# A change to a kernel

A Trainium2 kernel in raw Bass for eight cores. Each change is traced through the code before it is run; then its result is given, and at the end why.

## The inputs

From the reference program:

~~~python
kernel_name = 'mk_early_fusion_d1_tok_img1024_r4_94bd29'
~~~

The reference program's inputs, by name, type and shape, before any split over the cores:

~~~text
x: float32 [32, 3, 96, 96]
txt: float32 [32, 32, 256]
L0_tok_W: float32 [256, 768]
L0_tok_b: float32 [256]
L0_tok_pos_embd: float32 [1, 36, 256]
L0_attn_Wqkv: float32 [768, 256]
L0_attn_Wg: float32 [16, 256]
L0_attn_bg: float32 [16]
L0_attn_Wb: float32 [16, 256]
L0_attn_bb: float32 [16]
L0_attn_Wout: float32 [256, 256]
L0_ffn_router_w: float32 [256, 8]
L0_ffn_w1: float32 [8, 256, 256]
L0_ffn_w2: float32 [8, 256, 256]
L0_ffn_shared_gate_up: float32 [256, 512]
L0_ffn_shared_down: float32 [256, 256]
L0_ffn_shared_gate_w: float32 [256, 1]
~~~

## The kernel

This version passes the check below. Parts that the changes do not touch are left out, as marked.

~~~python
from contextlib import ExitStack
import concourse.bass as bass
from concourse import mybir
F32 = mybir.dt.float32
I32 = mybir.dt.int32
U32 = mybir.dt.uint32
ALU = mybir.AluOpType
ACT = mybir.ActivationFunctionType
AX = mybir.AxisListType
P = 128
CORES = 8
B_ALL = 32
# ... lines 13 to 15 left out
H, DH = 16, 16
# ... lines 17 to 19 left out
KP = PD // P
# ... lines 21 to 24 left out
STEPS = (PATCHES, TXT)
TILES = len(STEPS)
TOK = tuple(B * s for s in STEPS)
TOK_MAX = max(TOK)
PARTS = tuple(-(-t // P) for t in TOK)
DIMS = DH // KD
SUB = tuple(t // n for t, n in zip(TOK, PARTS))
C = 4
HALVES = 2
ROWS = DH // HALVES
# ... lines 35 to 38 left out
TURNS = ROWS // QUADS
CHUNKS = tuple(s // C for s in STEPS)
# ... lines 41 to 45 left out
KEYS_END, QUERIES_END = (NEWTON, NEWTON + ROOT_STEPS), (NEWTON + ROOT_STEPS,) * TILES
RSTD_BANK, GATE_BANK, PAIR_BANK, QK_BANK = (4, 6), (7, 7), (0, 0), (5, 7)
PAIRS_AT = (0, CHUNKS[0] * KK)
NORMS_AT = ((0, STEPS[0]), (2 * STEPS[0], 2 * STEPS[0] + STEPS[1]))
NORMS = 2 * sum(STEPS)
FIRST_NORMS = STEPS[0]
# ... lines 52 to 60 left out
PIECE = KP // PIECES
UNITS = E + 2
UP_BANKS = 3
# ... lines 64 to 70 left out
LAST_BANKS = (1, 2, 3, 4)
GROUPS = (((0, 3), (3, 6), (6, 9)), ((0, 3), (3, 8)))
DVE_SOLVES = ((0, 0), (0, 1), (1, 0))
POOL_SOLVES = ((0, 2), (1, 1))
CELL_BANK = {(0, 0): 6, (0, 1): 1, (0, 2): 2, (1, 0): 5, (1, 1): 7}
CELL_GROUPS = tuple(CELL_BANK)
CELL_MOST = 512 // (2 * C * DH)
CELLS_AT = {(0, 2): (0, 1), (0, 5): (0, 2), (0, 8): (1, 0)}
LANE_DIMS = (((0, 6), (6, DIMS)), ((0, DIMS),))
LANES_DONE = tuple(sum(len(p) for p in LANE_DIMS[:i + 1]) for i in range(TILES))
KEY_BANK, QUERY_BANK, VALUE_BANK = ((1, 2), (3,)), ((1, 2), (1,)), 3
def group_no(i, grp):
    return sum(len(g) for g in GROUPS[:i]) + grp
def cell_end(i, grp):
    a, b = GROUPS[i][grp]
    return min(b, a + CELL_MOST)
def largest_group(solves):
    return max(GROUPS[i][grp][1] - GROUPS[i][grp][0] for i, grp in solves)
def group_of(i, c):
    return next(n for n, (a, b) in enumerate(GROUPS[i]) if a <= c < b)
# ... lines 91 to 102 left out
POOL_CLEARED = 1 + 2 * TILES
# ... lines 104 to 106 left out
def fused_block(nc, patches, txt, consts, w_patch, w_qkvg, w_out, w_router, w_up, w_down, w_shared_up,
                w_shared_down, outs):
    with ExitStack() as ctx:
        def sb(name, shape, dt=F32):
            return ctx.enter_context(nc.sbuf_tensor(name, shape, dt))
        def per_tile(name, shape_of, dt=F32):
            return [sb(f"{name}{i}", shape_of(i), dt) for i in range(TILES)]
# ... lines 114 to 143 left out
        def heads(n, i, order="p (b k t) -> p b k t"):
            at = KD * (n * TOK[i] + (5 * TOK[0] if i else 0))
            return heads_room[:, at:at + KD * TOK[i]].rearrange(order, b=B, k=KD)
        q_s, k_s, q_sq, k_sq = ([heads(n, i) for i in range(TILES)] for n in range(4))
        v_s = [heads(4, i, "p (k b t) -> p k b t") for i in range(TILES)]
# ... lines 149 to 153 left out
        kin, qin = (per_tile(n, lambda i: [P, DH, STEPS[i]]) for n in ("kin", "qin"))
        vin = per_tile("vin", lambda i: [P, STEPS[i], ROWS])
        n2, inv, newt = (sb(n, [P, NORMS]) for n in ("n2", "inv", "newt"))
        bits = sb("bits", [P, FIRST_NORMS], I32)
        key_norms = [inv[:, NORMS_AT[i][0]:NORMS_AT[i][0] + STEPS[i]] for i in range(TILES)]
        query_norms = [inv[:, NORMS_AT[i][1]:NORMS_AT[i][1] + STEPS[i]] for i in range(TILES)]
# ... lines 160 to 165 left out
        A = per_tile("A", lambda i: [P, CHUNKS[i], C, C])
        X = per_tile("X", lambda i: [P, CHUNKS[i], C, ROWS + DH])
        dve_room = sb("dve_room", [P, largest_group(DVE_SOLVES), C - 1, ROWS + DH])
        pool_room = sb("pool_room", [P, largest_group(POOL_SOLVES), C - 1, ROWS + DH])
        kend = per_tile("kend", lambda i: [P, CHUNKS[i], DH, C])
        qdec = per_tile("qdec", lambda i: [P, CHUNKS[i], DH, C])
        PQ = per_tile("PQ", lambda i: [P, CHUNKS[i], C, C])
        S = sb("S", [P, sum(CHUNKS), ROWS, DH])
        prod = sb("prod", [P, ROWS, C, DH + 1])
        W = per_tile("W", lambda i: [P, CHUNKS[i], ROWS, C])
        terms = sb("terms", [P, ROWS, DH, C + 1])
        read = sb("read", [P, max(CHUNKS), DH + C, ROWS, C])
        def read_slots(i, c):
            flat = read[:, c].rearrange("p x r k -> p (x r k)")
            if c < SUM_END[i]:
                return flat.rearrange("p (x r k) -> p x r k", r=ROWS, k=C)
            return flat.rearrange("p (r k x) -> p x r k", r=ROWS, k=C)
        o_lane = per_tile("o_lane", lambda i: [P, ROWS, STEPS[i]])
# ... lines 184 to 201 left out
        hs = [room[:, 0:(E + 1) * KD * TOK[i]].rearrange("p (e k t) -> p e k t", e=E + 1, k=KD)
              for i, room in enumerate((heads_room, patch_room))]
# ... lines 204 to 206 left out
        bank = [ctx.enter_context(nc.psum_tensor(f"bank{n}", [P, 512], F32)) for n in range(8)]
        VAR, RSTD, LOGITS = TOK_MAX, 256, 400
# ... lines 209 to 214 left out
        def cell_operands(i, grp):
            a, b = GROUPS[i][grp][0], cell_end(i, grp)
            at = (b - a) * C * DH
            keys, ends = (bank[CELL_BANK[i, grp]][:, n * at:(n + 1) * at] for n in range(2))
            return (keys.rearrange("p (n c j) -> p n c j", c=C, j=DH), ends.rearrange("p (n j c) -> p n j c", j=DH, c=C))
        def bank_room(n, first):
            chunks, left = largest_group(DVE_SOLVES), C - 1
            flat = bank[n][:, first:first + chunks * left * (ROWS + DH)]
            return flat.rearrange("p (n s x) -> p n s x", n=chunks, s=left)
        solve_room = (dve_room, bank_room(4, 0), bank_room(0, 128))
        pairs_kept = bank[0][:, 352:352 + CHUNKS[1] * C * C].rearrange("p (n c s) -> p n c s", c=C, s=C)
# ... lines 226 to 240 left out
        out_stored = [sem(f"out_stored{i}") for i in range(TILES)]
# ... lines 242 to 247 left out
        (act_sq, act_rstd, act_k, act_q, act_v, k_in, v_in, q_in, act_ksq, act_qsq, act_lane_rstd, act_guard, act_cells, act_root, act_tanh, act_gate, act_neg,
         act_decay, act_sums, act_turned, act_t9, act_hs, act_h1, act_wmean, act_centred, act_pairs) = (
            sem(n) for n in ("act_sq", "act_rstd", "act_k", "act_q", "act_v", "k_in", "v_in", "q_in", "act_ksq", "act_qsq", "act_lane_rstd",
                             "act_guard", "act_cells", "act_root", "act_tanh", "act_gate", "act_neg", "act_decay", "act_sums", "act_turned", "act_t9",
                             "act_hs", "act_h1", "act_wmean", "act_centred", "act_pairs"))
        (pool_const, pool_rstd, pool_kkp, pool_qkp, pool_gam, pool_beta, pool_xv, pool_xk, pool_solve, pool_X,
         pool_kend, pool_gq, pool_qdec, pool_read, pool_hw) = (
            sem(n) for n in ("pool_const", "pool_rstd", "pool_kkp", "pool_qkp", "pool_gam", "pool_beta", "pool_xv",
                             "pool_xk", "pool_solve", "pool_X", "pool_kend", "pool_gq", "pool_qdec", "pool_read",
                             "pool_hw"))
        (dve_const, dve_h, dve_xc, dve_vare, dve_x2, dve_kkp, dve_n2, dve_z, dve_newton, dve_beta, dve_gi, dve_bgi,
         dve_first, dve_A, dve_xk, dve_solve, dve_X, dve_PQ, dve_prod, dve_w, dve_terms, dve_S, dve_o,
         dve_h1, dve_lg, dve_z9, dve_route, dve_comb, dve_hprod, dve_hw, dve_out, dve_scaled, dve_acc) = (
            sem(n) for n in ("dve_const", "dve_h", "dve_xc", "dve_vare", "dve_x2", "dve_kkp", "dve_n2", "dve_z",
                             "dve_newton", "dve_beta", "dve_gi", "dve_bgi", "dve_first", "dve_A", "dve_xk", "dve_solve",
                             "dve_X", "dve_PQ", "dve_prod", "dve_w", "dve_terms", "dve_S", "dve_o",
                             "dve_h1", "dve_lg", "dve_z9", "dve_route", "dve_comb", "dve_hprod", "dve_hw",
                             "dve_out", "dve_scaled", "dve_acc"))
# ... lines 266 to 272 stand in the diff
                eng.wait_ge(dve_first, i + 1)
                eng.tensor_tensor(X[i][:, a:b, :, ROWS:], kin[i].rearrange("p j (n c) -> p n c j", c=C)[:, a:b],
                                  first_k[i][:, a:b].unsqueeze(3).to_broadcast([P, b - a, C, DH]), ALU.mult)\
                   .then_inc(keys_done, 1)
            def product(s):
                left = C - 1 - s
                if s == 0:
                    eng.wait_ge(dve_A, (i + 1) * (C - 1))
                    eng.wait_ge(keys_done, at + 1)
                    eng.wait_ge(pool_xv, group_no(i, grp) + 1)
# ... lines 283 to 296 stand in the diff
        def key_products(eng, i, done):
            eng.wait_ge(act_k, i + 1)
            k = k_s[i].rearrange("p b k (n c) -> p (b k) n c", c=C)
            out = kk_prod[i][:].rearrange("p b k n s -> p (b k) n s")
            for c in range(1, C):
                at = c * (c - 1) // 2
                eng.tensor_tensor(out[:, :, :, at:at + c],
                                  k[:, :, :, c:c + 1].to_broadcast([P, B * KD, CHUNKS[i], c]), k[:, :, :, 0:c],
                                  ALU.mult).then_inc(done, 1)
        @block.sync
        def _(sp):
            for n in range(PIECES):
                at = slice(n * PIECE, (n + 1) * PIECE)
                sp.dma_start(xin[:, at], patches[:, at]).then_inc(ld_patch[n], 16)
# ... lines 311 to 313 left out
            sp.wait_ge(pe_qk, TILES)
# ... lines 315 to 322 left out
            sp.wait_ge(pe_v, TILES)
            sp.wait_ge(comb_stored, 16)
            sp.dma_start(wq_room[:, 0:(E + 1) * TOK[0]], comb_d.rearrange("t e -> (t e)").unsqueeze(0)
                         .to_broadcast([P, (E + 1) * TOK[0]])).then_inc(comb_in, 16)
            for i in range(TILES):
# ... lines 328 to 332 left out
            for i in range(TILES):
                sp.wait_ge(out_stored[i], 16)
        @block.tensor
        def _(pe):
            def matmuls(dst, pairs, done=None):
                for n, (l, r) in enumerate(pairs):
                    mm = pe.matmul(dst, l, r, start=(n == 0), stop=(n == len(pairs) - 1))
                if done is not None:
                    mm.then_inc(done, 1)
# ... lines 342 to 347 left out
            def attended_means(i):
                matmuls(bank[4][:, 0:TOK[i]],
                        [(mean_w[:], h[i][:, d, :]) for d in range(KD)]
                        + [(wo_mean[:, n:n + 1].to_broadcast([P, P]), o_heads[i][:, n]) for n in range(TURNS)], pe_mean)
# ... lines 352 to 358 left out
            def deviations(i):
                s = SUB[i]
                pe.wait_ge(pool_rstd, norm_no(1, i) + 1)
                for part in range(PARTS[i]):
                    matmuls(stats(1, i)[:, RSTD + part * s:RSTD + (part + 1) * s],
                            [(rstd[i][:, part:part + 1].to_broadcast([s, P]), ident[0:s, 0:s])],
                            pe_rstd if part == PARTS[i] - 1 else None)
            def by_lane(dst, pairs_of, done):
                for b in range(B):
                    matmuls(dst[b * QUAD:(b + 1) * QUAD], pairs_of(b), done if b == B - 1 else None)
            def lane_deviations(i):
                t, s = STEPS[i], SUB[i]
                def of(col):
                    def pairs(b):
                        part, first = divmod(b * t, s)
                        return [(col[:, part:part + 1].to_broadcast([s, QUAD]), ident[0:s, first:first + t])]
                    return pairs
# ... lines 376 to 405 left out
            def head_sums(dst, of, done):
                by_lane(dst, lambda b: [(heads_of, of(b, blk)) for blk in range(KD)], done)
            def key_lanes(i, part):
# ... lines 409 to 411 left out
                elif i == 0:
                    pe.wait_ge(act_ksq, 1)
                else:
                    pe.wait_ge(act_k, TILES)
                    pe.wait_ge(v_in, TILES)
                dims_by_lane(i, part, KEY_BANK, k_s[i], pe_klanes)
            def query_lanes(i, part):
                if i == 0 and part == 0:
                    pe.wait_ge(act_qsq, TILES)
                elif i == 0:
                    pe.wait_ge(act_ksq, TILES)
                else:
                    pe.wait_ge(act_q, TILES)
                    pe.wait_ge(q_in, 1)
                dims_by_lane(i, part, QUERY_BANK, q_s[i], pe_qlanes)
            def dims_by_lane(i, part, banks, of, done):
# ... lines 428 to 433 left out
                mm.then_inc(done, 1)
# ... lines 435 to 442 left out
            def key_products(i):
                pe.wait_ge((dve_kkp, pool_kkp)[i], C - 1)
                if i == 1:
                    pe.wait_ge(dve_A, C - 1)
# ... lines 447 to 450 left out
            def other_norms(i, m, done=None):
                pe.wait_ge((act_ksq, act_qsq)[m], i + 1)
                if i == 0:
                    pe.wait_ge(act_guard, 1)
                at = NORMS_AT[i][m] - FIRST_NORMS
                head_sums(bank[NORM_BANK[1]][:, at:at + STEPS[i]], lambda b, blk: (k_sq, q_sq)[m][i][:, b, blk], done)
            def query_products(i):
                pe.wait_ge(pool_qkp, (i + 1) * C)
                if i == 0:
                    pe.wait_ge(dve_vare, TILES)
                else:
                    pe.wait_ge(dve_z, TILES)
                head_sums(qk_sums(i), lambda b, blk: qk_prod[i][:, b, blk].rearrange("p n s -> p (n s)"), pe_qk)
            def output_sums(i, n):
# ... lines 465 to 468 left out
                elif i:
                    pe.wait_ge(dve_h1, i)
                matmuls(bank[4][:, 0:(b - a) * ROWS * C].rearrange("p (n x) -> p n x", n=b - a),
                        [(ident, read[:, a:b, x].rearrange("p n r c -> p n (r c)")) for x in range(DH + C)],
# ... lines 473 to 491 left out
            def router(i):
# ... lines 493 to 498 left out
                for part in range(PARTS[i]):
                    at = LOGITS + part * 16
                    matmuls(bank[LOGITS_BANK[i]][0:s, at:at + E + 1],
                            [(x2[i][:, d, part * s:(part + 1) * s], wr[:, d, :]) for d in range(KD)],
                            pe_router if part == PARTS[i] - 1 else None)
            def up(i, u, dst, x):
# ... lines 505 to 509 left out
                for f in range(KD):
                    cols = slice(f * P, (f + 1) * P)
                    shared = slice((u - E) * F + f * P, (u - E) * F + (f + 1) * P)
                    matmuls(dst[:, f * t:(f + 1) * t],
                            [(wu[:, u, d, cols] if u < E else wsu[:, d, shared], x[:, d, :]) for d in range(KD)],
# ... lines 515 to 530 left out
            def down(n):
                e, t = FIRST_DOWN[n], TOK[0]
                if n == 0:
                    pe.wait_ge(ld_down, 16)
                    pe.wait_ge(dve_PQ, TILES * C)
# ... lines 536 to 540 left out
                for blk in range(KD):
                    cols = slice(blk * P, (blk + 1) * P)
                    for f in range(KD):
                        mm = pe.matmul(bank[5 + blk][:, 0:t], wd[:, e, f, cols] if e < E else wsd[:, f, cols],
# ... lines 545 to 547 left out
            def last_up(n):
                u = LAST_UP[n]
                if n < len(LAST_BANKS):
                    if LAST_BANKS[n] == 4:
                        pe.wait_ge(dve_h1, TILES)
# ... lines 553 to 555 left out
                else:
# ... lines 557 to 559 left out
                    elif old == E + 1:
                        pe.wait_ge(dve_hprod, TILES)
                    else:
                        pe.wait_ge(act_hs, E + 2 + LAST_HIDDEN.index(old))
                if u < EARLY[1]:
                    pe.wait_ge(dve_xc, norm_no(1, 1) + 1)
                else:
                    pe.wait_ge(dve_x2, TILES)
                up(1, u, bank[LAST_BANKS[n % len(LAST_BANKS)]], xc[1] if u < EARLY[1] else x2[1])
            def last_down(n):
# ... lines 570 to 574 left out
                if e == E:
                    pe.wait_ge(dve_hprod, TILES)
                else:
                    pe.wait_ge(act_hs, E + 2 + LAST_HIDDEN.index(e))
# ... lines 579 to 622 left out
            other_norms(0, 1)
# ... lines 624 to 627 left out
            other_norms(1, 0)
            other_norms(1, 1, pe_n2)
# ... lines 630 to 653 left out
            for u in range(EARLY[0], UNITS):
                first_up(u)
                if u in SUMS_AT:
                    output_sums(1, SUMS_AT.index(u))
# ... lines 658 to 682 left out
        def _(act):
            act.preload_act_table_set("silu_and_others")
            for n in range(PIECES):
                at = slice(n * PIECE, min((n + 1) * PIECE, KP - 1))
                act.dma_start(wp[:, at], w_patch[:, at]).then_inc(ld_wpatch[n], 16)
# ... lines 688 to 697 left out
            def lane_deviations(i):
# ... lines 699 to 703 left out
                act.activation(copies, sums[:, t:2 * t].unsqueeze(1).to_broadcast([P, i + 1, t]), ACT.Copy,
                               scale=EPS_N2).then_inc(act_guard, 1)
# ... lines 706 to 708 left out
            def projected(dst, at, i, ready, done):
                act.wait_ge(ready, i + 1)
                act.activation(dst[i].rearrange("p b k t -> p k b t"), by_batch(at, i), ACT.Copy).then_inc(done, 1)
# ... lines 712 to 722 left out
            def lanes(dst, i, part, banks, ready, done):
                act.wait_ge(ready, (i and LANES_DONE[i - 1]) + part + 1)
                by_dim = dst[i][:].rearrange("p (k j) t -> p k j t", k=KD)
                act.activation(by_dim[:, :, slice(*LANE_DIMS[i][part])], lane_block(banks[i][part], i, part), ACT.Copy)\
                   .then_inc(done, 1)
# ... lines 728 to 739 left out
                    act.activation(gate_t[i][:, m], gate_z[i][:, m], ACT.Tanh, scale=0.5, bias=half_gate[:, m:m + 1])\
                       .then_inc(act_tanh, 1)
                act.wait_ge(act_tanh, 2 * (i + 1))
                act.activation(gate[i][:], gate_t[i][:], ACT.Copy, scale=0.5, bias=0.5).then_inc(act_gate, 1)
            def decay(i, c):
                g = CHUNK0[i] + c
                if g == sum(CHUNKS) - 1:
                    return
                act.wait_ge(dve_S, g + 1)
                act.wait_ge(pool_gam, (i + 1) * C)
                act.activation(terms[:, :, :, C], S[:, g], ACT.Copy, scale=gam[i][:, c, C - 1, 0:1])\
                   .then_inc(act_decay, 1)
            def negated_values(i, c):
# ... lines 753 to 759 stand in the diff
                    act.wait_ge(dve_w, g)
                act.activation(prod[:, :, :, DH], X[i][:, c, :, 0:ROWS].rearrange("p c r -> p r c"), ACT.Copy,
                               scale=-1.0).then_inc(act_neg, 1)
# ... lines 763 to 770 stand in the diff
                if grp or i:
                    act.wait_ge(dve_PQ, (i + 1) * C)
                    act.wait_ge(q_in, LANES_DONE[1])
                if (i, grp) == (1, 1):
                    act.wait_ge(dve_lg, 1)
                act.activation(ends, kend[i][:, a:b], ACT.Copy).then_inc(act_cells, 1)
                act.activation(keys, X[i][:, a:b, :, ROWS:], ACT.Copy).then_inc(act_cells, 1)
            def sums(i, n):
                a, b = SUMS[i][n]
                act.wait_ge(pe_sums, SUM0[i] + n + 1)
                act.activation(o_lane[i][:, :, a * C:b * C].rearrange("p r (n c) -> p n r c", c=C),
                               bank[4][:, 0:(b - a) * ROWS * C].rearrange("p (n r c) -> p n r c", r=ROWS, c=C),
                               ACT.Copy).then_inc(act_sums, 1)
            def pairs():
                act.wait_ge(dve_A, TILES * (C - 1))
                for s in range(C - 1):
                    act.activation(pairs_kept[:, :, s + 1:C, s], A[1][:, :, s + 1:C, s], ACT.Copy).then_inc(act_pairs, 1)
# ... lines 788 to 809 left out
            def last_hidden(e):
                n = LAST_UP.index(e)
# ... lines 812 to 817 left out
                act.activation(hs[1][:, e], src, ACT.Silu).then_inc(act_hs, 1)
            def last_tokens_turned():
                act.wait_ge(pe_h1, 1)
                act.activation(out_s[1][:], bank[7][0:TOK[1], 0:D], ACT.Copy).then_inc(act_h1, 1)
            def route_tanh(i):
                act.wait_ge(dve_z9, 2 * (i + 1))
                act.activation(t9[i][:], z9[i][:], ACT.Tanh, scale=0.5).then_inc(act_t9, 1)
            squares(0, 0)
            squares(0, 1)
            keys(0)
            lane_deviations(0)
            gates(0)
            key_lanes(0, 0)
            key_lanes(0, 1)
# ... lines 832 to 841 stand in the diff
                    lambda: query_lanes(1, 0)]
            for c in range(CHUNKS[0]):
                if c:
                    negated_values(0, c)
                    decay(0, c)
                if c == 1:
                    act.preload_act_table_set("sqrt_and_others")
                    roots()
                    act.preload_act_table_set("silu_and_others")
                for _ in range(LANES_PLAN[c]):
                    late.pop(0)()
                if (0, c) in CELLS_AT:
                    cells(*CELLS_AT[0, c])
                if c == SUMS[0][0][1]:
                    pairs()
# ... lines 857 to 863 left out
            behind = {1: [lambda: deviations(0)],
                      2: [lambda: route_tanh(0), lambda: hidden(1), lambda: hidden(2), lambda: cells(1, 1), lambda: hidden(3),
# ... lines 866 to 885 left out
        def _(pool):
            pool.memset(minus_half[:], -0.5).then_inc(pool_const, 1)
            for i in range(TILES):
# ... lines 889 to 896 left out
            def query_products(i):
# ... lines 898 to 901 left out
                for c in range(C):
                    at = c * (c + 1) // 2
                    pool.tensor_tensor(out[:, :, :, at:at + c + 1],
                                       q[:, :, :, c:c + 1].to_broadcast([P, B * KD, CHUNKS[i], c + 1]),
                                       k[:, :, :, 0:c + 1], ALU.mult).then_inc(pool_qkp, 1)
            def by_chunk(ap):
                return ap.rearrange("p j (n c) -> p n c j", c=C)
            def wide(ap, width):
                return ap.unsqueeze(3).to_broadcast([*ap.shape, width])
            def by_dim(ap):
                return ap.rearrange("p j (n c) -> p n j c", c=C)
            def over_dims(ap):
                return ap.unsqueeze(2).to_broadcast([P, ap.shape[1], DH, C])
            def decays(i):
# ... lines 916 to 922 left out
                for c in range(1, C):
                    pool.wait_ge(pool_gam, i * C + c)
                    pool.tensor_tensor(gam[i][:, :, c, 0:c + 1], gam[i][:, :, c - 1, 0:c + 1],
                                       alpha[:, :, c:c + 1].to_broadcast([P, n, c + 1]), ALU.mult).then_inc(pool_gam, 1)
            def value_weights(i):
                pool.wait_ge(act_gate, i + 1)
                pool.tensor_tensor(beta_v[i][:], gate[i][:, 1], rstd_l[i][:], ALU.mult).then_inc(pool_beta, 1)
            def values(i, grp):
                a, b = GROUPS[i][grp]
                pool.wait_ge(v_in, i + 1)
                pool.wait_ge(pool_beta, i + 1)
                pool.tensor_tensor(X[i][:, a:b, :, 0:ROWS], vin[i][:].rearrange("p (n c) r -> p n c r", c=C)[:, a:b],
                                   wide(beta_v[i][:].rearrange("p (n c) -> p n c", c=C)[:, a:b], ROWS), ALU.mult)\
                    .then_inc(pool_xv, 1)
            def last_keys(i, grp):
                a, b = GROUPS[i][grp]
                pool.wait_ge(k_in, LANES_DONE[i])
                pool.wait_ge(dve_gi, i + 1)
                pool.tensor_tensor(kend[i][:, a:b], by_dim(kin[i])[:, a:b], over_dims(gi[i][:, a:b, C - 1]), ALU.mult).then_inc(pool_kend, 1)
            def query_decays(i):
                inv_q = query_norms[i].rearrange("p (n c) -> p n c", c=C)
                pool.wait_ge(dve_newton, QUERIES_END[i])
                pool.tensor_tensor(first_q[i][:], gam[i][:, :, :, 0], inv_q, ALU.mult).then_inc(pool_gq, 1)
                pool.wait_ge(dve_gi, i + 1)
                pool.tensor_tensor(gq[i][:], gi[i][:], wide(inv_q, C), ALU.mult).then_inc(pool_gq, 1)
            def queries(i, grp):
                a, b = GROUPS[i][grp]
                pool.wait_ge(q_in, LANES_DONE[i])
                pool.wait_ge(pool_gq, 2 * i + 1)
                pool.tensor_tensor(qdec[i][:, a:b], by_dim(qin[i])[:, a:b], over_dims(first_q[i][:, a:b]), ALU.mult).then_inc(pool_qdec, 1)
            def read_out(i, c):
                g = CHUNK0[i] + c
                grp = group_of(i, c)
                if i:
                    if c < SUM_END[0]:
                        pool.wait_ge(pe_sums, next(n + 1 for n, (a, b) in enumerate(SUMS[0]) if a <= c < b))
                    else:
                        pool.wait_ge(dve_o, c - SUM_END[0] + 1)
                if g == 0:
                    pool.memset(read_slots(0, 0)[:, 0:DH], 0.0).then_inc(pool_read, 1)
                else:
                    pool.wait_ge(dve_S, g + 1)
                    if c == GROUPS[i][grp][0] or g == 1:
                        pool.wait_ge(pool_qdec, group_no(i, grp) + 1)
                    shape = [P, DH, ROWS, C]
                    pool.tensor_tensor(read_slots(i, c)[:, 0:DH],
                                       S[:, g].rearrange("p r j -> p j r").unsqueeze(3).to_broadcast(shape),
                                       qdec[i][:, c].unsqueeze(2).to_broadcast(shape), ALU.mult).then_inc(pool_read, 1)
                pool.wait_ge(dve_w, g + 1)
                if c == 0:
                    pool.wait_ge(dve_PQ, (i + 1) * C)
                shape = [P, C, ROWS, C]
                pool.tensor_tensor(read_slots(i, c)[:, DH:DH + C],
                                   W[i][:, c].rearrange("p r s -> p s r").unsqueeze(3).to_broadcast(shape),
                                   PQ[i][:, c].unsqueeze(2).to_broadcast(shape), ALU.mult).then_inc(pool_read, 1)
            def weighted(e):
                pool.wait_ge(act_hs, e + 1)
                pool.wait_ge(comb_in, 16)
                pool.tensor_tensor(hs[0][:, e], hs[0][:, e], cb[:, e].unsqueeze(1).to_broadcast([P, KD, TOK[0]]),
# ... lines 982 to 988 stand in the diff
            last_keys(0, 0)
            values(0, 0)
            key_products(pool, 1, pool_kkp)
            query_products(0)
            values(0, 1)
            last_keys(0, 1)
            values(0, 2)
            last_keys(0, 2)
            query_products(1)
            decays(1)
            value_weights(1)
            solve = solving(0, 2)
            for part in solve[:POOL_AHEAD]:
# ... lines 1002 to 1004 left out
            last_solve = solving(1, 1)
# ... lines 1006 to 1022 left out
        def _(dve):
# ... lines 1024 to 1026 left out
            dve.tensor_scalar(half_gate[:], cst[:, C_GATE:C_GATE + 2], 0.5, None, ALU.mult)\
               .then_inc(dve_const, 1)
            dve.tensor_copy(dims_of[:].rearrange("p j (h g) -> p j h g", g=HALVES),
                            ident.rearrange("p (h j) -> p j h", j=DIMS).unsqueeze(3)
                            .to_broadcast([P, DIMS, H, HALVES])).then_inc(dve_const, 1)
            def patch_tokens():
                pos = cst[:, C_POS:C_HEADS].rearrange("p (k t) -> p k t", k=KD)
                for blk in range(KD):
                    dve.wait_ge(pe_patch, blk + 1)
                    ins = dve.scalar_tensor_tensor(
# ... lines 1037 to 1039 left out
                        pos[:, blk].unsqueeze(1).to_broadcast([P, B, PATCHES]), ALU.add, ALU.add)
                ins.then_inc(dve_h, 1)
            def centred(i):
                t = TOK[i]
                dve.wait_ge(pe_mean, i + 1)
                dve.tensor_tensor(xc[i][:], h[i][:],
                                  stats(0, i)[:, 0:t].unsqueeze(1).to_broadcast([P, KD, t]), ALU.subtract)\
# ... lines 1047 to 1051 left out
            def normalised(i):
                t = TOK[i]
                dve.wait_ge(pe_rstd, i + 1)
                dve.tensor_tensor(x2[i][:], xc[i][:],
                                  stats(1, i)[:, RSTD:RSTD + t].unsqueeze(1).to_broadcast([P, KD, t]), ALU.mult)\
                   .then_inc(dve_x2, 1)
            def gate_logits(i):
                t = STEPS[i]
                dve.wait_ge(pe_gate, i + 1)
                dve.wait_ge(act_lane_rstd, i + 1)
                dve.tensor_tensor(gate_z[i][:], bank[GATE_BANK[i]][:, 0:2 * t].rearrange("p (m t) -> p m t", m=2),
                                  rstd_l[i][:].unsqueeze(1).to_broadcast([P, 2, t]), ALU.mult).then_inc(dve_z, 1)
            def guarded(turn):
                width = (FIRST_NORMS, NORMS - FIRST_NORMS)[turn]
                at = turn * FIRST_NORMS
                dve.wait_ge(pe_n2, turn + 1)
                dve.wait_ge(act_guard, turn + 1)
                dve.tensor_tensor(n2[:, at:at + width], bank[NORM_BANK[turn]][:, 0:width], guard_l[:, 0:width], ALU.max)\
                   .then_inc(dve_n2, 1)
            def newton(squares, guess, half_step):
                return [lambda: dve.tensor_tensor(half_step, guess, guess, ALU.mult),
                        lambda: dve.scalar_tensor_tensor(half_step, half_step, -0.5, squares, ALU.mult, ALU.mult),
                        lambda: dve.scalar_tensor_tensor(guess, half_step, 1.5, guess, ALU.add, ALU.mult)]
            def first_inverse_norms():
                squares, guess, half_step = (ap[:, 0:FIRST_NORMS] for ap in (n2, inv, newt))
                def step(k, run):
                    def part():
                        if k:
                            dve.wait_ge(dve_newton, k)
                        else:
                            dve.wait_ge(dve_n2, 1)
                        run().then_inc(dve_newton, 1)
                    return part
                runs = [lambda: dve.tensor_scalar(bits[:], squares.bitcast(I32), 1, None, ALU.logical_shift_right),
                        lambda: dve.tensor_scalar(guess.bitcast(I32), bits[:], -1, MAGIC, ALU.mult, ALU.add),
                        *newton(squares, guess, half_step) * 3]
                return [step(k, run) for k, run in enumerate(runs)]
            def other_inverse_norms():
                squares, guess, half_step = (ap[:, FIRST_NORMS:NORMS] for ap in (n2, inv, newt))
                def step(k, run):
                    def part():
                        if k == 0:
                            dve.wait_ge(dve_n2, 2)
                        elif k == 1:
                            dve.wait_ge(act_root, 1)
                        else:
                            dve.wait_ge(dve_newton, NEWTON + k)
                        run().then_inc(dve_newton, 1)
                    return part
                runs = [lambda: dve.reciprocal(half_step, squares), *newton(squares, guess, half_step)]
                return [step(k, run) for k, run in enumerate(runs)]
            def by_chunk(ap):
                return ap.rearrange("p j (n c) -> p n c j", c=C)
            def couplings(i):
# ... lines 1106 to 1108 left out
                def betas():
                    dve.wait_ge(dve_newton, KEYS_END[i])
                    dve.wait_ge(act_gate, i + 1)
                    dve.tensor_tensor(beta_i[i][:], gate[i][:, 1].rearrange("p (n c) -> p n c", c=C), inv_k,
                                      ALU.mult).then_inc(dve_beta, 1)
                def decays():
                    dve.wait_ge(pool_gam, (i + 1) * C)
                    dve.tensor_tensor(gi[i][:], gam[i][:, :, :, 1:C + 1],
                                      inv_k.unsqueeze(2).to_broadcast([P, n, C, C]), ALU.mult).then_inc(dve_gi, 1)
                def first():
                    dve.wait_ge(dve_beta, i + 1)
                    dve.tensor_tensor(first_k[i][:], gam[i][:, :, :, 0], beta_i[i][:], ALU.mult).then_inc(dve_first, 1)
                def weighted_decays():
                    dve.wait_ge(dve_gi, i + 1)
                    dve.tensor_tensor(bgi[i][:], gi[i][:], beta_i[i][:].unsqueeze(3).to_broadcast([P, n, C, C]),
                                      ALU.mult).then_inc(dve_bgi, 1)
                def with_products():
                    dve.wait_ge(dve_bgi, i + 1)
                    dve.wait_ge(pe_kk, i + 1)
                    for c in range(1, C):
                        at = c * (c - 1) // 2
                        dve.tensor_tensor(A[i][:, :, c, 0:c], kk[:, :, at:at + c], bgi[i][:, :, c, 0:c], ALU.mult)\
                           .then_inc(dve_A, 1)
                return [betas, decays, first, weighted_decays, with_products]
            def query_couplings(i):
                qk = qk_sums(i).rearrange("p (n s) -> p n s", s=QK)
                def couple(c):
                    at = c * (c + 1) // 2
# ... lines 1137 to 1139 left out
                        dve.wait_ge(pool_gq, 2 * (i + 1))
                    dve.tensor_tensor(PQ[i][:, :, 0:c + 1, c], qk[:, :, at:at + c + 1], gq[i][:, :, c, 0:c + 1],
                                      ALU.mult).then_inc(dve_PQ, 1)
                return [lambda c=c: couple(c) for c in range(C)]
            def outputs(i, c):
                dve.wait_ge(pool_read, READS * (CHUNK0[i] + c + 1))
                dve.tensor_reduce(o_lane[i][:, :, c * C:(c + 1) * C], read_slots(i, c).rearrange("p x r k -> p r k x"), AX.X,
                                  ALU.add).then_inc(dve_o, 1)
            def chunk(i, c, fill):
                g = CHUNK0[i] + c
                shape = [P, ROWS, C, DH]
                grp = group_of(i, c)
                first = c == GROUPS[i][grp][0]
# ... lines 1153 to 1159 stand in the diff
                keys, ends = X[i][:, c, :, ROWS:], kend[i][:, c]
                n, cells_done = c - GROUPS[i][grp][0], 2 * CELL_GROUPS.index((i, grp))
                in_bank = n < CELL_MOST
                if in_bank:
                    keys, ends = (ap[:, n] for ap in cell_operands(i, grp))
                    if n == 0 and g:
                        dve.wait_ge(act_cells, cells_done + 2)
                if g == 0:
                    dve.tensor_copy(W[i][:, c], values).then_inc(dve_w, 1)
                    fill()
                    fill()
                else:
                    dve.tensor_tensor(prod[:, :, :, 0:DH], S[:, g].unsqueeze(2).to_broadcast(shape),
                                      keys.unsqueeze(1).to_broadcast(shape), ALU.mult)\
# ... lines 1174 to 1177 left out
                    dve.tensor_reduce(W[i][:, c], prod[:], AX.X, ALU.add, negate=True).then_inc(dve_w, 1)
# ... lines 1179 to 1183 left out
                if first:
                    if g == 0:
                        dve.wait_ge(act_cells, cells_done + 2)
                    elif not in_bank:
                        dve.wait_ge(pool_kend, group_no(i, grp) + 1)
                shape = [P, ROWS, DH, C]
                dve.tensor_tensor(terms[:, :, :, 0:C], W[i][:, c].unsqueeze(2).to_broadcast(shape),
                                  ends.unsqueeze(1).to_broadcast(shape), ALU.mult)\
# ... lines 1192 to 1196 left out
                dve.tensor_reduce(S[:, g + 1], terms[:], AX.X, ALU.add).then_inc(dve_S, 1)
                fill()
            def attended(i):
                dve.wait_ge(pe_wout, i + 1)
                dve.tensor_tensor(xc[i][:], xc[i][:], blocks(7, i), ALU.subtract).then_inc(dve_xc, 1)
            def residual(i):
# ... lines 1203 to 1205 left out
                dve.tensor_tensor(h1[i][:], xc[i][:], bank[4][:, 0:t].unsqueeze(1).to_broadcast([P, KD, t]), ALU.add)\
                   .then_inc(dve_h1, 1)
            ROUTE = [11 + 2 * n for n in PARTS]
            def routing(i):
                s, n, r = SUB[i], PARTS[i], sum(ROUTE[:i])
                shape = [s, n, E]
                iota = cst[0:s, C_IOTA:C_IOTA + E].unsqueeze(1).to_broadcast(shape)
                t = t9[i][:, :, 0:E]
                def step(after, run):
                    def part():
                        dve.wait_ge(dve_route, r + 2 * n + after)
                        run().then_inc(dve_route, 1)
# ... lines 1218 to 1227 left out
                def less_largest():
                    dve.wait_ge(dve_route, r + n)
                    dve.tensor_tensor(z9[i][:, :, 0:E], lg[i][:, :, 0:E], top8[i][:, :, 0:1].to_broadcast(shape),
                                      ALU.subtract).then_inc(dve_z9, 1)
# ... lines 1232 to 1234 left out
                def denominators():
                    dve.wait_ge(act_t9, i + 1)
                    dve.tensor_scalar(den[i][:], t, -1.0, 1.0, ALU.mult, ALU.add).then_inc(dve_route, 1)
                def weights():
                    dve.wait_ge(dve_route, r + ROUTE[i])
                    dve.tensor_tensor(comb[i][:, :, 0:E], chosen[i][:], rsum[i][:].unsqueeze(2).to_broadcast(shape),
                                      ALU.mult).then_inc(dve_comb, 1)
                return [
# ... lines 1243 to 1246 left out
                    step(1, lambda: dve.tensor_tensor(mask1[i][:], iota, topf[i][:, :, 0:1].to_broadcast(shape),
                                                      ALU.is_equal)),
                    step(2, lambda: dve.reciprocal(rden[i][:], den[i][:])),
                    step(1, lambda: dve.tensor_tensor(mask2[i][:], iota, topf[i][:, :, 1:2].to_broadcast(shape),
                                                      ALU.is_equal)),
                    step(4, lambda: dve.scalar_tensor_tensor(ex[i][:], t, 1.0, rden[i][:], ALU.add, ALU.mult)),
                    step(5, lambda: dve.tensor_tensor(mask[i][:], mask1[i][:], mask2[i][:], ALU.add)),
                    step(6, lambda: dve.tensor_reduce(esum[i][:], ex[i][:], AX.X, ALU.add)),
                    step(0, lambda: dve.tensor_scalar(comb[i][:, :, E:E + 1], t9[i][:, :, E:E + 1], 0.5, 0.5, ALU.mult,
                                                      ALU.add)),
                    step(7, lambda: dve.tensor_tensor(chosen[i][:], ex[i][:], mask[i][:], ALU.mult)),
# ... lines 1258 to 1260 left out
            def shared_product(i):
                if i == 0:
                    count, src = UNITS, bank[1 + (E + 1) % UP_BANKS]
                    dve.wait_ge(act_hs, E + 1)
                else:
                    n = LAST_UP.index(E + 1)
                    count, src = UNITS + n + 1, bank[LAST_BANKS[n % len(LAST_BANKS)]]
                    dve.wait_ge(act_hs, E + 2 + LAST_HIDDEN.index(E))
                dve.wait_ge(pe_up, count)
                dve.tensor_tensor(hprod[i][:], src[:, 0:KD * TOK[i]].rearrange("p (k t) -> p k t", k=KD), hs[i][:, E],
                                  ALU.mult).then_inc(dve_hprod, 1)
            def weighted(e):
# ... lines 1273 to 1277 left out
                dve.tensor_tensor(hs[0][:, e], hprod[0][:] if e == E else hs[0][:, e],
                                  cb[:, e].unsqueeze(1).to_broadcast([P, KD, TOK[0]]), ALU.mult).then_inc(dve_hw, 1)
# ... lines 1280 to 1285 left out
            def scaled(i, e):
                if i == 0:
                    count, at = e + 1, 1 + e % UP_BANKS
                    if e == 0:
                        dve.wait_ge(pe_qlanes, LANES_DONE[1])
                else:
                    n = LAST_UP.index(e)
                    count, at = UNITS + n + 1, LAST_BANKS[n % len(LAST_BANKS)]
                dve.wait_ge(pe_up, count)
                dve.wait_ge(act_rstd, i + 1)
                dve.tensor_tensor(hs[i][:, e], blocks(at, i),
                                  rstd_all[i][:].unsqueeze(1).to_broadcast([P, KD, TOK[i]]), ALU.mult)\
                   .then_inc(dve_scaled, 1)
            def added(n):
                e = LAST_DOWN[n]
                dve.wait_ge(pe_last_down, n + 1)
                if n == 0:
                    dve.wait_ge(act_h1, 1)
                    dve.wait_ge(dve_comb, TILES)
                else:
                    dve.wait_ge(dve_acc, n)
                dve.scalar_tensor_tensor(out_s[1][:], bank[5 + n % 2][0:TOK[1], 0:D], comb[1][:, 0, e:e + 1],
                                         out_s[1][:], ALU.mult, ALU.add).then_inc(dve_acc, 1)
            patch_tokens()
            centred(0)
            centred(1)
            variance(0, 0)
# ... lines 1313 to 1337 stand in the diff
            spread(query_couplings(1), [(0, 7, 1), (0, 7, 2), (0, 7, 3), (0, 7, 4)])
            spread([lambda: outputs(0, 7), lambda: outputs(0, 8)], [(0, 8, 1), (0, 8, 2)])
            parts = ([lambda: attended(0), lambda: residual(0), lambda: variance(1, 0), lambda: normalised(0),
                      *(lambda e=e: scaled(0, e) for e in range(EARLY[0]))] + routing(0))
            spread(parts, [(1, 0, 1), (1, 0, 3), (1, 0, 4), (1, 1, 1), (1, 1, 3)] + [(1, 1, 4)] * 9 + [(1, 2, 0)] * (len(parts) - 14))
            spread([lambda e=e: weighted(e) for e in range(POOL_WEIGHTS, POOL_WEIGHTS + len(WEIGHTS_AT))],
                   [(1, *at) for at in WEIGHTS_AT])
            for c, (at, gap) in OUTPUTS_AT.items():
                gaps[1][at][gap].append(lambda c=c: outputs(1, c))
            for i in range(TILES):
                for c in range(CHUNKS[i]):
                    turn = iter(gaps[i][c])
                    def fill():
# ... lines 1351 to 1371 left out
def kernel(x, txt, L0_tok_W, L0_tok_b, L0_tok_pos_embd, L0_attn_Wqkv, L0_attn_Wg, L0_attn_bg, L0_attn_Wb, L0_attn_bb,
# ... lines 1373 to 1379 left out
    def blocked(w):
        return a(w).reshape(-1, P, w.shape[-1]).transpose(1, 0, 2)
# ... lines 1382 to 1393 left out
    by_row = w_v.reshape(H, HALVES, ROWS, D).transpose(2, 0, 1, 3).reshape(D, D)
# ... lines 1395 to 1407 left out
    px = x.shape[-1] // side
# ... lines 1409 to 1414 left out
    aps = {k: nc.dram_tensor(k, v.shape, F32, kind="ExternalInput").ap() for k, v in ins[0].items()}
    outs = [nc.dram_tensor(f"out{i}", shape, F32, kind="ExternalOutput").ap()
            for i, shape in enumerate(((P, KD, TOK[0]), (TOK[1], D)))]
    fused_block(nc, outs=outs, **aps)
    results = run_bass_kernel_spmd(nc, ins, core_ids=list(range(CORES))).results
    image, text = (np.stack([results[c][f"out{i}"] for c in range(CORES)]) for i in range(TILES))
    image = image.reshape(CORES, P, KD, B, PATCHES).transpose(0, 3, 4, 2, 1).reshape(B_ALL, PATCHES, D)
    return np.concatenate([image, text.reshape(B_ALL, TXT, D)], axis=1)
~~~

## The check

Each version is built for the chip and then run in the instruction-level simulator with its race detector on. The run must end, and the outputs must be finite and agree with the reference within bounds. A version can fail by a data race, a semaphore race, a deadlock, NaN or inf, wrong values, a read of memory that it has not written, or a refusal by the build. The simulator fills memory that was never written with NaN and refuses most reads of bytes that still belong to an earlier tile.

## Change 1, to the kernel above

~~~diff
--- before.py
+++ after.py
@@ -266,7 +266,7 @@
         block = ctx.enter_context(nc.Block())
         def norm_no(phase, i):
             return phase * TILES + i
-        def solves(eng, i, grp, at, keys_done, product_done, done, room, pairs=None):
+        def solves(eng, i, grp, at, counted, keys_done, product_done, done, room, pairs=None):
             a, b = GROUPS[i][grp]
             def keys():
                 eng.wait_ge(k_in, LANES_DONE[i])
@@ -283,14 +283,14 @@
                     if pairs is not None:
                         eng.wait_ge(act_pairs, C - 1)
                 if at or s:
-                    eng.wait_ge(done, at * (C - 1) + s)
+                    eng.wait_ge(done, counted * (C - 1) + s)
                 shape = [P, b - a, left, ROWS + DH]
                 eng.tensor_tensor(room[:, 0:b - a, 0:left], X[i][:, a:b, s:s + 1].to_broadcast(shape),
                                   (A[i] if pairs is None else pairs)[:, a:b, s + 1:C, s].unsqueeze(3).to_broadcast(shape), ALU.mult)\
                    .then_inc(product_done, 1)
             def subtract(s):
                 left = C - 1 - s
-                eng.wait_ge(product_done, at * (C - 1) + s + 1)
+                eng.wait_ge(product_done, counted * (C - 1) + s + 1)
                 eng.tensor_tensor(X[i][:, a:b, s + 1:C], X[i][:, a:b, s + 1:C], room[:, 0:b - a, 0:left],
                                   ALU.subtract).then_inc(done, 1)
             return [keys] + [part for s in range(C - 1) for part in (lambda s=s: product(s), lambda s=s: subtract(s))]
@@ -753,7 +753,7 @@
                 g = CHUNK0[i] + c
                 grp = group_of(i, c)
                 if (i, grp) in DVE_SOLVES:
-                    act.wait_ge(dve_X, (DVE_SOLVES.index((i, grp)) + 1) * (C - 1))
+                    act.wait_ge(dve_X, (DVE_SOLVES.index((i, grp)) + 2) * (C - 1))
                 else:
                     act.wait_ge(pool_X, (POOL_SOLVES.index((i, grp)) + 1) * (C - 1))
                 if g > 1:
@@ -763,8 +763,11 @@
             def cells(i, grp):
                 a, b = GROUPS[i][grp][0], cell_end(i, grp)
                 keys, ends = cell_operands(i, grp)
-                if (i, grp) in DVE_SOLVES:
-                    act.wait_ge(dve_X, (DVE_SOLVES.index((i, grp)) + 1) * (C - 1))
+                if (i, grp) == (0, 0):
+                    act.wait_ge(act_guard, TILES)
+                    act.wait_ge(dve_X, C - 1)
+                elif (i, grp) in DVE_SOLVES:
+                    act.wait_ge(dve_X, (DVE_SOLVES.index((i, grp)) + 2) * (C - 1))
                 else:
                     act.wait_ge(pool_X, (POOL_SOLVES.index((i, grp)) + 1) * (C - 1))
                 act.wait_ge(pool_kend, group_no(i, grp) + 1)
@@ -832,10 +835,10 @@
             values(0)
             value_lanes(0)
             lane_deviations(1)
+            cells(0, 0)
             queries(0)
             gates(1)
             keys(1)
-            cells(0, 0)
             values(1)
             queries(1)
             late = [lambda: value_lanes(1), lambda: query_lanes(0, 0), lambda: query_lanes(0, 1), lambda: key_lanes(1, 0),
@@ -982,7 +985,7 @@
                                    ALU.mult).then_inc(pool_hw, 1)
             deviation(0, 0)
             def solving(i, grp):
-                return solves(pool, i, grp, POOL_SOLVES.index((i, grp)), pool_xk, pool_solve, pool_X, pool_room)
+                return solves(pool, i, grp, POOL_SOLVES.index((i, grp)), POOL_SOLVES.index((i, grp)), pool_xk, pool_solve, pool_X, pool_room)
             deviation(0, 1)
             decays(0)
             value_weights(0)
@@ -1153,7 +1156,7 @@
                 if g:
                     dve.wait_ge(dve_S, g + 1)
                 if first and (i, grp) in DVE_SOLVES:
-                    dve.wait_ge(dve_X, (DVE_SOLVES.index((i, grp)) + 1) * (C - 1))
+                    dve.wait_ge(dve_X, (DVE_SOLVES.index((i, grp)) + 2) * (C - 1))
                 elif first:
                     dve.wait_ge(pool_X, (POOL_SOLVES.index((i, grp)) + 1) * (C - 1))
                 values = X[i][:, c, :, 0:ROWS].rearrange("p c r -> p r c")
@@ -1313,25 +1316,45 @@
             key_products(dve, 0, dve_kkp)
             def solving(i, grp):
                 at = DVE_SOLVES.index((i, grp))
-                return solves(dve, i, grp, at, dve_xk, dve_solve, dve_X, solve_room[at], pairs_kept if i else None)
+                return solves(dve, i, grp, at, at + 1, dve_xk, dve_solve, dve_X, solve_room[at], pairs_kept if i else None)
             guarded(0)
             keys_norms, other_norms = first_inverse_norms(), other_inverse_norms()
             gate_logits(0)
             for part in keys_norms[:2] + [lambda: variance(0, 1)] + keys_norms[2:] + couplings(0):
                 part()
-            for n, part in enumerate(solving(0, 0)):
-                part()
-                if n == 2:
-                    gate_logits(1)
+            def first_solve(cols, ready, count):
+                a, b = GROUPS[0][0]
+                ready()
+                for s in range(C - 1):
+                    left = C - 1 - s
+                    shape = [P, b - a, left, cols.stop - cols.start]
+                    product = dve_room[:, 0:b - a, 0:left, cols]
+                    if count + s:
+                        dve.wait_ge(dve_X, count + s)
+                    dve.tensor_tensor(product, X[0][:, a:b, s:s + 1, cols].to_broadcast(shape),
+                                      A[0][:, a:b, s + 1:C, s].unsqueeze(3).to_broadcast(shape), ALU.mult)\
+                       .then_inc(dve_solve, 1)
+                    dve.wait_ge(dve_solve, count + s + 1)
+                    dve.tensor_tensor(X[0][:, a:b, s + 1:C, cols], X[0][:, a:b, s + 1:C, cols], product,
+                                      ALU.subtract).then_inc(dve_X, 1)
+            def keys_ready():
+                solving(0, 0)[0]()
+                dve.wait_ge(dve_A, C - 1)
+                dve.wait_ge(dve_xk, 1)
+            def values_ready():
+                dve.wait_ge(pool_xv, 1)
+            first_solve(slice(ROWS, ROWS + DH), keys_ready, 0)
+            first_solve(slice(0, ROWS), values_ready, C - 1)
+            gate_logits(1)
             gaps = [[[[] for _ in range(5)] for _ in range(CHUNKS[i])] for i in range(TILES)]
             def spread(parts, places):
                 for part, (i, c, gap) in zip(parts, places, strict=True):
                     gaps[i][c][gap].append(part)
             def free(i, first, gaps_of=range(5)):
                 return [(i, c, gap) for c in range(first, CHUNKS[i]) for gap in gaps_of]
-            gaps[0][1][0].append(lambda: guarded(1))
-            spread(other_norms, [(0, 1, 0)] + [(0, 1, 4)] * 3)
-            spread(solving(0, 1), [(0, 1, 1), (0, 1, 1), (0, 1, 3), (0, 1, 3), (0, 1, 4), (0, 2, 0), (0, 2, 1)])
+            gaps[0][1][2].append(lambda: guarded(1))
+            spread(other_norms, [(0, 1, 2)] + [(0, 2, 0)] * 3)
+            spread(solving(0, 1), [(0, 1, 1), (0, 1, 1), (0, 1, 3), (0, 1, 3), (0, 1, 4), (0, 2, 1), (0, 2, 1)])
             spread(query_couplings(0), [(0, 2, 4)] * C)
             parts = couplings(1) + solving(1, 0)
             spread(parts, free(0, FILL_FROM)[:len(parts)])
~~~

### Trace

1. The diff, in order.
 - `solves` gains `counted`, used in the waits on `done` and `product_done`.
 - `negated_values` waits on `dve_X` with index + 2.
 - `cells(0, 0)` waits `act_guard` TILES and `dve_X` C-1; the other DVE groups use + 2. It writes bank 6.
 - ACT order: `cells(0, 0)` moves in front of `queries(0)`, `gates(1)`, `keys(1)`.
 - Pool's `solving` passes its own index twice.
 - `chunk` waits with + 2.
 - DVE: `first_solve` runs twice (key columns 8:24, value columns 0:8), with `gate_logits(1)` after both.
 - `guarded(1)` moves from gap (0,1,0) to (0,1,2); the root steps move to (0,1,2) and (0,2,0); `solving(0, 1)` keeps its five places in chunk 1, and its sixth moves to (0,2,1).

2. Semaphore counts of the first solve. C is 4 and ROWS is 8, DH 16.
 - Key pass, `count` 0: s=0 has no `dve_X` wait, makes `dve_solve` 1, waits for 1, and the subtract makes `dve_X` 1. s=1 waits `dve_X` 1. s=2 ends with both at 3.
 - Value pass, `count` 3: s=0 waits `dve_X` 3, makes `dve_solve` 4 and waits for it. The last subtract makes `dve_X` 6.
 - `dve_room` reuse is ordered, because each product waits for the preceding subtract's increment.
 - `dve.wait_ge(dve_xk, 1)`, `dve_A` 3 and `pool_xv` 1 cover the reads.

3. Counts of the later solves. Group (0,1) has `counted` 2: s=0 waits `dve_X` 6, its product waits `dve_solve` 7, and it ends at 9. Group (1,0) has `counted` 3 and ends at 12. Consumers wait (0+2)*3 = 6, 9 and 12. `keys_done` still uses `at + 1`: `dve_xk` 2 and 3. Pool with 0 and 1 is as before. These counts agree.

4. Does `cells(0, 0)` read X too early? It copies `X[i][:, a:b, :, ROWS:]`, final once `dve_X` is 3. The value pass and `values(0, 0)` touch only columns 0:8, so the bytes are disjoint. `kend` is covered by `pool_kend` 1. The DVE waits `act_cells` 2 before it uses the bank copies in chunk 0.

5. Bank 6 at the earlier time. `CELL_BANK[0,0]` is 6 and `RSTD_BANK` is `(4, 6)`. The new `act.wait_ge(act_guard, TILES)` waits for the last instruction of `lane_deviations(1)`, which reads `sums[:, t:2 * t]`. Cells fill columns 0:384. DVE reads of earlier statistics precede its third `dve_X` increment. The projections' banks stand in left-out lines, so nothing rests on them.

6. Can the ACT move deadlock? ACT waits for DVE's key pass, which needs `k_in` 2 (`key_lanes(0, 0)` and `(0, 1)`, issued earlier), `act_gate` 1 (`gates(0)`, earlier), `pe_kk` 1, and Pool's `decays(0)`. The value pass needs `values(0, 0)`, hence `v_in` 1 from `value_lanes(0)`, also earlier. `gate_logits(1)` then frees `gates(1)`. Pool's `key_products(pool, 1, ...)`, which needs `keys(1)`, stands behind `values(0, 0)`. PE's place for `key_products(0)` is left out; no printed line puts it behind `queries(0)`.

7. The moved root steps. Step 0 now runs at (0,1,2); ACT reaches `roots()` after `decay(0, 1)`, which needs only chunk 0's S and `pool_gam` 4. Steps 1 to 3 at (0,2,0) wait `act_root`; ACT has `roots()` before `negated_values(0, 2)`, so no cycle. `query_couplings(0)` at (0,2,4) needs `pool_gq` 2, which follows `dve_newton` 15. `cells(0, 1)` on ACT comes after `decay(0, 2)`, so chunk 2 can finish. This part terminates.

8. `guarded(1)` against `solving(0, 1)`. Gap (0,1,1) holds that solve's keys and its s=0 product. Its room is `solve_room[1]`, `bank_room(4, 0)`: 3*3*24 = 216 columns of bank 4 from column 0. `guarded(1)` now sits in the later gap (0,1,2) and reads `bank[NORM_BANK[1]]`, columns from 0. Before, it ran in (0,1,0), ahead of every bank 4 write of this solve. Which bank is `NORM_BANK[1]`?

9. Its definition is left out, but printed waits point to it. PE's `other_norms` writes `bank[NORM_BANK[1]]` and for i=0 waits `act_guard` 1. PE does not read `guard_l`; that wait protects PSUM which `lane_deviations(0)` has just read. The lane sums are in `RSTD_BANK[i]`: the new bank 6 write is guarded by `act_guard` 2, which matches tile 1 in 6 and therefore tile 0 in `RSTD_BANK[0]` = 4. So `NORM_BANK[1]` is very probably bank 4.

10. Consequence if it is bank 4. The width is NORMS - 36. With CHUNKS 9 and 8, STEPS are 36 and 32, so NORMS is 136 and the norms fill columns 0:100, inside 0:216. The only printed DVE wait on PE's norms is `dve.wait_ge(pe_n2, turn + 1)` inside `guarded(1)`. The s=0 product waits `dve_A` 3, `dve_xk` 2, `pool_xv` 2 and `dve_X` 6; none is an increment of `other_norms(0, 1)`, `(1, 0)` or `(1, 1, pe_n2)`. DVE can then write bank 4 while PE writes it, and `guarded(1)` reads a bank holding a mix of product and norms. The Trainium skill's PSUM page says that two engines on the same bank and quadrant at once is an error, whichever columns they touch.

11. Does an indirect chain order it? DVE's chunk 1 takes `act_neg`, and ACT may first have drained some lanes from PE, according to `LANES_PLAN`, which is left out. Should ACT have drained PE's value lanes before that `act_neg`, and should these stand behind `other_norms(1, 1, pe_n2)`, the writes would be ordered, but the product would still overwrite the norms before `guarded(1)` reads them. The values would then be wrong. PE's norms need `act_qsq` 2, and `queries(0)` and `queries(1)` have just been delayed behind `cells(0, 0)`, which makes a late PE write more likely.

12. Weighing. Counts, first-solve ordering and the ACT move hold on the printed lines. The weak place is the product into bank 4 at (0,1,1) ahead of `guarded(1)` at (0,1,2). It rests on the inference that `NORM_BANK[1]` is 4, supported by the `act_guard` wait in `other_norms`. The expected first failure is an unordered PE and DVE access to bank 4, with wrong values as the second possibility.

Verdict before the run: it fails with a data race (chance of passing: 24 in 100).

### Result

The version failed with a data race.

~~~text
PsumBankConflict: PSUM bank conflict (core 0): DVE WRITE(bank4) and the earlier PE WRITE(bank4) both use PSUM bank 4, partitions 0-31, and nothing orders them: the earlier instruction is PE instruction #192 and engine DVE is only synchronized with PE instructions through #182.
Prior Instruction I-306 :  PE Matmult out=[dt.float32@bank4_set+68:[[512, 32], [1, 32]]] in=[dt.float32@heads_room_set+1984:[[2720, 128], [1, 32]], dt.float32@cst_set+74:[[244, 128], [1, 32]]] start_tensor_calc=False stop_tensor_calc=True tile_size=(128, 32) tile_position=(0, 0) 
Current Instruction I-1450 : DVE TensorTensor wait:S[dve_X]>=6 out=[dt.float32@bank4_set:[[512, 128], [1, 216]]] in=[dt.float32@X0_set+288:[[864, 128], [96, 3], [0, 3], [1, 24]], dt.float32@A0_set+52:[[144, 128], [16, 3], [4, 3], [0, 24]]] op=AluOpType.mult  update:S[dve_solve]++1
~~~

## Trying a fix

Steps 8 to 10 found this. PE #192 writes column 68, the 32 columns of `other_norms(1, 1, pe_n2)` (104 - 36); DVE I-1450 writes 216 columns at `dve_X` 6, `solving(0, 1)`'s first product. `guarded(1)`, with its `pe_n2` wait, must precede that product; `dve_n2` must also be waited for.

~~~diff
--- before.py
+++ after.py
@@ -1353,6 +1353,6 @@
             def free(i, first, gaps_of=range(5)):
                 return [(i, c, gap) for c in range(first, CHUNKS[i]) for gap in gaps_of]
-            gaps[0][1][2].append(lambda: guarded(1))
-            spread(other_norms, [(0, 1, 2)] + [(0, 2, 0)] * 3)
+            gaps[0][1][1].append(lambda: guarded(1))
+            spread(other_norms, [(0, 1, 1)] + [(0, 2, 0)] * 3)
             spread(solving(0, 1), [(0, 1, 1), (0, 1, 1), (0, 1, 3), (0, 1, 3), (0, 1, 4), (0, 2, 1), (0, 2, 1)])
             spread(query_couplings(0), [(0, 2, 4)] * C)
~~~

Gap (0,1,1) then holds `guarded(1)`, the reciprocal with its `dve_n2` wait, the keys and the product. Every norm is written and read before bank 4 is overwritten, and no count changes. The earlier wait on `pe_n2` is still later than the original one in (0,1,0), so a deadlock is unlikely. A second fault may remain in the earlier bank 6 copy or in the later root steps, which the run has not fully reached. Chance of passing: 77 in 100.

The patched version passed the check.

The run confirms that `guarded(1)` and root step 0 in gap (0,1,1), ahead of the product, cure the fault; the patched version was not run on a chip. It gives up one of the two gaps by which the change delayed them. Gap (0,1,0), their old place, would also put them ahead of the product; that was not run. The cause's "`dve_n2` must also be waited for" is unproven: the wait moved along with step 0, and no run tested the order without it.

## Why change 1 failed

The deciding rule comes from the message and the PSUM page: two engines on one bank and quadrant must be ordered, whichever columns they touch. Before the change, `guarded(1)` stood in gap (0,1,0), so its wait on PE's norms and its read of them both came ahead of the product.

A chip would be exposed too (not run): overlapping accesses raise `PSUM_COLLISION`, and even without overlap whichever write lands second destroys the other's data where the two share columns: norms that `guarded(1)` has not read yet, or products that the s=0 subtract in (0,1,3) still has to read.

The trace in hindsight. Steps 8 to 10 decided it. Three side remarks in the trace are false, and the verdict rests on none of them. Step 3 says that the product of group (0,1) waits `dve_solve` 7: the product makes that count, and the subtract waits for it. Step 7 says that root steps 1 to 3 wait `act_root`: only step 1 does, and steps 2 and 3 wait `dve_newton`, which puts them behind it. Step 11 says that `queries(1)` has just been delayed behind `cells(0, 0)`: it stood behind it before the change too, and only `queries(0)` is newly behind it.

Step 9 inferred `NORM_BANK[1]` from `act_guard`, its definition being left out; the message confirms bank 4. Step 11 left an indirect order through ACT open, since `LANES_PLAN` is not printed; the message closes that, as #182 precedes #192. Step 6 left PE's place for `key_products(0)` open; the patched version keeps that ACT order and its run ended. The wrong values named second would come from the same placement; the failing run stopped at the conflict and did not show them, and the patched version no longer has that placement.

To carry over. When a step that waits for and reads a PSUM bank is moved later in a fill schedule, check every reuse of that bank as scratch that relied on them: on the same engine as on another, it must still be ordered after the moved wait and read.
